# A change to a kernel

A Trainium2 kernel in Tile for eight cores. Each change is traced through the code before it is run; then its result is given, and at the end why.

## The reference

~~~python
import numpy as np
import jax
import jax.numpy as jnp
def _softmax(x, axis=-1):
    return jax.nn.softmax(x, axis=axis)
def _gelu(x):
    return jax.nn.gelu(x, approximate=True)
def _silu(x):
    return jax.nn.silu(x)
def _sigmoid(x):
    return jax.nn.sigmoid(x)
def _layernorm(x, axis=-1, eps=1e-05):
    m = jnp.mean(x, axis=axis, keepdims=True)
    v = jnp.var(x, axis=axis, keepdims=True)
    return (x - m) / jnp.sqrt(v + eps)
def _scatter_add(tgt, idx, src, axis=0):
    return tgt.at[idx].add(src)
def _segment_sum(src, seg, n):
    return jax.ops.segment_sum(src, seg, n)
kernel_name = 'mk_sandwich_d1_jaxref_r2_826f98'
def setup_float32(seed: int=0):
    np.random.seed(seed)
    _w = jnp.asarray
    def _L0_attn_setup():
        import math
        import jax, jax.numpy as jnp
        import numpy as np
        N_HEAD = 16
        STEP_DIM = 4
        def _make_mask(T):
            m = jnp.tril(jnp.ones((T, T), dtype=jnp.float32))
            cols = jnp.arange(T)
            keep_col = cols % STEP_DIM != STEP_DIM - 1
            return m * keep_col[None, :].astype(jnp.float32)
        key = jax.random.key(0)
        ks = jax.random.split(key, 9)
        B, T, C = (2, 1024, 512)
        s = 1.0 / math.sqrt(C)
        return {'x': jax.random.normal(ks[0], (B, T, C), dtype=jnp.float32), 'Wq': jax.random.normal(ks[1], (C, C), dtype=jnp.float32) * s, 'bq': jnp.zeros((C,), dtype=jnp.float32), 'Wk': jax.random.normal(ks[2], (C, C), dtype=jnp.float32) * s, 'bk': jnp.zeros((C,), dtype=jnp.float32), 'Wv': jax.random.normal(ks[3], (C, C), dtype=jnp.float32) * s, 'bv': jnp.zeros((C,), dtype=jnp.float32), 'Wp': jax.random.normal(ks[4], (C, C), dtype=jnp.float32) * s, 'bp': jnp.zeros((C,), dtype=jnp.float32)}
    _L0_attn_in = _L0_attn_setup()
    def _L0_ffn_setup():
        import jax, jax.numpy as jnp
        import numpy as np
        NUM_OPS, B, T, D = (8, 8, 256, 512)
        key = jax.random.key(0)
        k1, k2, k3, k4 = jax.random.split(key, 4)
        x = jax.random.normal(k1, (B, T, D), dtype=jnp.float32)
        W = jax.random.normal(k2, (NUM_OPS, D, D), dtype=jnp.float32) * 0.02
        b = jnp.zeros((NUM_OPS, D), dtype=jnp.float32)
        logits = 0.001 * jax.random.normal(k3, (NUM_OPS,), dtype=jnp.float32)
        u = jax.random.uniform(k4, (NUM_OPS,), dtype=jnp.float32, minval=1e-06, maxval=1.0 - 1e-06)
        return {'x': x, 'W': W, 'b': b, 'logits': logits, 'u': u}
    _L0_ffn_in = _L0_ffn_setup()
    _d = {'L0_attn_x': _L0_attn_in['x'], 'L0_attn_Wq': _L0_attn_in['Wq'], 'L0_attn_bq': _L0_attn_in['bq'], 'L0_attn_Wk': _L0_attn_in['Wk'], 'L0_attn_bk': _L0_attn_in['bk'], 'L0_attn_Wv': _L0_attn_in['Wv'], 'L0_attn_bv': _L0_attn_in['bv'], 'L0_attn_Wp': _L0_attn_in['Wp'], 'L0_attn_bp': _L0_attn_in['bp'], 'L0_ffn_W': _L0_ffn_in['W'], 'L0_ffn_b': _L0_ffn_in['b'], 'L0_ffn_logits': _L0_ffn_in['logits'], 'L0_ffn_u': _L0_ffn_in['u']}
    _x0 = _d['L0_attn_x']
    _d['L0_attn_x'] = jax.random.normal(jax.random.fold_in(jax.random.key(0), 1), (4, 2048, 512), dtype=_x0.dtype)
    del _x0
    return _d
def reference_float32(L0_attn_x, L0_attn_Wq, L0_attn_bq, L0_attn_Wk, L0_attn_bk, L0_attn_Wv, L0_attn_bv, L0_attn_Wp, L0_attn_bp, L0_ffn_W, L0_ffn_b, L0_ffn_logits, L0_ffn_u):
    def _L0_attn_ref(x, Wq, bq, Wk, bk, Wv, bv, Wp, bp):
        import math
        import jax, jax.numpy as jnp
        import numpy as np
        N_HEAD = 16
        STEP_DIM = 4
        def _make_mask(T):
            m = jnp.tril(jnp.ones((T, T), dtype=jnp.float32))
            cols = jnp.arange(T)
            keep_col = cols % STEP_DIM != STEP_DIM - 1
            return m * keep_col[None, :].astype(jnp.float32)
        B, T, C = x.shape
        H = N_HEAD
        D = C // H
        def heads(y):
            return y.reshape(B, T, H, D).transpose(0, 2, 1, 3)
        q = heads(x @ Wq + bq)
        k = heads(x @ Wk + bk)
        v = heads(x @ Wv + bv)
        att = jnp.einsum('bhtd,bhsd->bhts', q, k) * (1.0 / math.sqrt(D))
        mask = _make_mask(T)
        att = jnp.where(mask[None, None, :, :] == 0, -jnp.inf, att)
        att = jax.nn.softmax(att, axis=-1)
        y = jnp.einsum('bhts,bhsd->bhtd', att, v)
        y = y.transpose(0, 2, 1, 3).reshape(B, T, C)
        return y @ Wp + bp
    def _L0_ffn_ref(x, W, b, logits, u):
        import jax, jax.numpy as jnp
        import numpy as np
        NUM_OPS, B, T, D = (8, 8, 256, 512)
        gumbel = -jnp.log(-jnp.log(u))
        idx = jnp.argmax(jax.nn.log_softmax(logits) + gumbel)
        out = jnp.einsum('btd,de->bte', x, W[idx]) + b[idx]
        return out
    x = L0_attn_x
    x = x + _layernorm(_L0_attn_ref(_layernorm(x, axis=-1), L0_attn_Wq, L0_attn_bq, L0_attn_Wk, L0_attn_bk, L0_attn_Wv, L0_attn_bv, L0_attn_Wp, L0_attn_bp), axis=-1)
    x = x + _layernorm(_L0_ffn_ref(_layernorm(x, axis=-1), L0_ffn_W, L0_ffn_b, L0_ffn_logits, L0_ffn_u), axis=-1)
    return x
_drawn_inputs = setup_float32
def setup_float32(seed=0):
    import zlib
    import numpy as np
    out = dict(_drawn_inputs(seed))
    spreads = {'L0_attn_bq': (0.0, 0.1),
     'L0_attn_bk': (0.0, 0.1),
     'L0_attn_bv': (0.0, 0.1),
     'L0_attn_bp': (0.0, 0.1),
     'L0_ffn_b': (0.0, 0.1)}
    factors = {}
    for name, (base, spread) in spreads.items():
        noise = np.random.default_rng([zlib.crc32(name.encode()), seed]).standard_normal(out[name].shape)
        drawn = base * np.exp(spread * noise) if base else spread * noise
        out[name] = jnp.asarray(drawn.astype(out[name].dtype))
    for name, factor in factors.items():
        out[name] = (out[name] * factor).astype(out[name].dtype)
    return out
def setup_inputs():
    return {k: jnp.asarray(v).astype(jnp.bfloat16) for k, v in setup_float32(0).items()}
def reference(**inputs):
    out = reference_float32(**{k: v.astype(jnp.float32) for k, v in inputs.items()})
    return jax.tree.map(lambda v: v.astype(jnp.bfloat16), out)
~~~

## The kernel

This version passes the check below.

~~~python
import numpy as np
import concourse.bass as bass
import concourse.tile as tile
from concourse import mybir
from concourse.libnrt import PhysicalAddress, get_dma_mask_from_physical, logical_to_physical_core_id
BF = mybir.dt.bfloat16
F32 = mybir.dt.float32
ACT = mybir.ActivationFunctionType
OP = mybir.AluOpType
PSUM = bass.MemoryType.PSUM
NCORE = 8
D = 512
NH = 16
HD = 32
NCH = 4
CU = 64
QC = 256
KC = 384
EPS = 1e-5
SCALE = 1.0 / float(np.sqrt(HD))
DIAG = [(0, 256), (84, 172), (168, 88)]
BAND = 88
NP = 8
LAG = 2
def input_shard_spec():
    return {"L0_attn_x": (("core_a", "core_b"), None, None)}
def _key_time(p, i, key):
    j, w = divmod(key, 128)
    own = w // 64 == i
    u, r = divmod(64 * j + w % 64, 3)
    return 8 * u + 4 * (p if own else 1 - p) + r
def _mask_table():
    out = np.zeros((2, 128, 2, 3, BAND), np.float32)
    for p in range(2):
        for i in range(2):
            for j in range(3):
                for k in range(128):
                    t_key = _key_time(p, i, 128 * j + k)
                    for q in range(BAND):
                        uq, r = divmod(DIAG[j][0] + q, 4)
                        out[p, k, i, j, q] = float(t_key <= 8 * uq + 4 * p + r)
    return out
def _row_order():
    out = np.zeros((128, 128), np.float32)
    for u in range(32):
        for r in range(4):
            out[4 * u + r, 64 * (r % 2) + 32 * (r // 2) + u] = 1.0
    return out
def kernel(tc, ins, outs):
    nc = tc.nc
    x, out = ins["L0_attn_x"], outs[0]
    pid = nc.partition_id()
    par = pid % 2
    mask_dram = nc.inline_tensor(_mask_table().reshape(2, 128, 6 * BAND), name="causal_masks")
    perm_dram = nc.inline_tensor(_row_order(), name="row_order")
    ident_dram = nc.inline_tensor(np.eye(128, dtype=np.float32), name="ident128")
    ctx = []
    def pool(name, bufs=1, space=None):
        cm = tc.tile_pool(name=name, bufs=bufs, space=space) if space else tc.tile_pool(name=name, bufs=bufs)
        p = cm.__enter__()
        ctx.append(cm)
        return p
    const = pool("const")
    big = pool("big")
    work = pool("work", 2)
    xpool = pool("xpool", 5)
    xnpool = pool("xnpool", 8)
    small = pool("small", 6)
    ppool = pool("ppool", NP)
    ps_s = pool("ps_s", 3, PSUM)
    ps_pv = pool("ps_pv", 1, PSUM)
    ps_m = pool("ps_m", 1, PSUM)
    xo_d = x[0].rearrange("(c u h s k) d -> h c s u (k d)", c=NCH, u=CU, h=2, s=2, k=2)
    x_own = [big.tile([128, 2, D], BF, name=f"x_own{c}") for c in range(NCH)]
    def load_own(c, eng):
        for s in range(2):
            eng.dma_start(
                out=x_own[c][64 * s : 64 * s + 64].rearrange("p k d -> p (k d)"),
                in_=xo_d[bass.ds(par, 1), c, s].rearrange("o u e -> (o u) e"),
            )
    w_sb = {}
    def load_w(n, eng):
        w_sb[n] = const.tile([128, 4, D], BF, name=f"w_{n}")
        eng.dma_start(out=w_sb[n][:], in_=ins[f"L0_attn_W{n}"].rearrange("(a p) e -> p a e", p=128))
    ident_f = const.tile([128, 128], F32, name="ident_f")
    ident = const.tile([128, 128], BF, name="ident")
    perm = const.tile([128, 128], BF, name="perm")
    masks = const.tile([128, 2, 3, BAND], BF, name="masks")
    bq = const.tile([128, 4], BF, name="bq")
    bk = const.tile([128, 4], BF, name="bk")
    bvc = const.tile([128, 4], BF, name="bvc")
    bp = const.tile([128, D], BF, name="bp")
    bpr = const.tile([1, D], BF, name="bpr")
    nc.vector.memset(bp[:], 0.0)
    def load_half(c, s, eng):
        eng.dma_start(
            out=x_own[c][64 * s : 64 * s + 64].rearrange("p k d -> p (k d)"),
            in_=xo_d[bass.ds(par, 1), c, s].rearrange("o u e -> (o u) e"),
        )
    load_half(0, 0, nc.sync)
    load_half(0, 1, nc.scalar)
    nc.gpsimd.dma_start(out=ident[:], in_=ident_dram[:, :])
    load_half(1, 0, nc.scalar)
    load_w("k", nc.sync)
    nc.scalar.preload_act_table_set("natural_log_exp_and_others")
    load_half(1, 1, nc.sync)
    with nc.allow_non_contiguous_dma("bias columns"):
        nc.sync.dma_start(out=bk[:], in_=ins["L0_attn_bk"].rearrange("(a p) -> p a", p=128))
        load_w("v", nc.sync)
        load_w("q", nc.sync)
        nc.sync.dma_start(out=bq[:], in_=ins["L0_attn_bq"].rearrange("(a p) -> p a", p=128))
        for c in (2, 3):
            load_own(c, nc.sync)
        load_w("p", nc.sync)
        nc.sync.dma_start(out=bvc[:], in_=ins["L0_attn_bv"].rearrange("(a p) -> p a", p=128))
    nc.sync.dma_start(out=bpr[:], in_=ins["L0_attn_bp"][:].unsqueeze(0))
    lg = small.tile([1, 8], BF, name="lg")
    uu = small.tile([1, 8], BF, name="uu")
    nc.gpsimd.dma_start(out=masks[:].rearrange("p i j q -> p (i j q)"), in_=mask_dram[bass.ds(par, 1)].rearrange("o p e -> (o p) e"))
    nc.gpsimd.dma_start(out=lg[:], in_=ins["L0_ffn_logits"][:].unsqueeze(0))
    nc.gpsimd.dma_start(out=uu[:], in_=ins["L0_ffn_u"][:].unsqueeze(0))
    nc.gpsimd.dma_start(out=perm[:], in_=perm_dram[:, :])
    epst = const.tile([128, 1], F32, name="epst")
    nc.vector.memset(epst[:], EPS)
    w_f = const.tile([128, 4, D], BF, name="w_f")
    b_f = const.tile([128, D], BF, name="b_f")
    bfr = const.tile([1, D], BF, name="bfr")
    row0 = const.tile([128, 128], BF, name="row0")
    nc.vector.memset(row0[:], 0.0)
    nc.vector.memset(row0[0:1, :], 1.0)
    nc.vector.memset(b_f[:], 0.0)
    sel = {n: const.tile([1, 8], F32, name=f"sel_{n}") for n in ("l1", "l2", "sh", "ex", "sc0", "score", "m8")}
    sel1 = {n: const.tile([1, 1], F32, name=f"sel_{n}") for n in ("mx", "se", "lse")}
    i8 = const.tile([1, 8], mybir.dt.uint32, name="i8")
    i8i = const.tile([1, 8], mybir.dt.int32, name="i8i")
    def select_a():
        nc.scalar.activation(sel["l1"][:], uu[:], ACT.Ln)
        nc.scalar.activation(sel["l2"][:], sel["l1"][:], ACT.Ln, scale=-1.0)
        nc.vector.reduce_max(sel1["mx"][:], lg[:], axis=mybir.AxisListType.X)
        nc.vector.tensor_scalar(sel["sh"][:], lg[:], sel1["mx"][:], None, OP.subtract)
    def select_b():
        nc.scalar.activation(sel["ex"][:], sel["sh"][:], ACT.Exp, accum_out=sel1["se"][:])
        nc.scalar.activation(sel1["lse"][:], sel1["se"][:], ACT.Ln)
    def select_c():
        nc.vector.tensor_scalar(sel["sc0"][:], sel["sh"][:], sel1["lse"][:], None, OP.subtract)
        nc.vector.tensor_tensor(sel["score"][:], sel["sc0"][:], sel["l2"][:], OP.subtract)
        nc.vector.max_with_indices(sel["m8"][:], i8[:], sel["score"][:])
        nc.vector.tensor_copy(i8i[:], i8[:])
        _, vals = nc.values_load_multi_w_load_instructions(i8i[0:1, 0:1], engines=[mybir.EngineType.SP], min_val=0, max_val=7, skip_runtime_bounds_check_because="an index of the eight scores")
        idx = vals[0]
        nc.sync.dma_start(out=w_f[:], in_=ins["L0_ffn_W"][bass.ds(idx, 1)].rearrange("o (a p) e -> p (o a) e", p=128))
        nc.sync.dma_start(out=bfr[:], in_=ins["L0_ffn_b"][bass.ds(idx, 1)])
    def value_bias(ptile):
        for a in range(4):
            nc.tensor.matmul(ptile[0:1, :], bvc[:, a : a + 1], w_sb["p"][:, a], start=a == 0, stop=a == 3)
        nc.vector.tensor_tensor(bpr[:], ptile[0:1, :], bpr[:], OP.add)
    def center(w, row, brow, a):
        v = w[:, a] if a < 4 else brow[:]
        n = 128 if a < 4 else 1
        st = small.tile([128, 6], F32, name="st")
        mv = small.tile([128, 2], F32, name="mvc")
        nc.vector.bn_stats(st[0:n], v)
        nc.vector.bn_aggr(mv[0:n], st[0:n])
        nc.vector.tensor_scalar(v if a < 4 else row[0:1, :], v, mv[0:n, 0:1], None, OP.subtract)
    pow_c = const.tile([128, 4], F32, name="pow_c")
    nc.gpsimd.memset(pow_c[:], -0.5)
    def rstd_of(mv, n, on_act):
        r = small.tile([128, n], F32, name="rs%d" % n)
        if on_act:
            l = small.tile([128, n], F32, name="rl%d" % n)
            nc.scalar.activation(l[:], mv[:, :, 1], ACT.Ln, bias=epst[:])
            nc.scalar.activation(r[:], l[:], ACT.Exp, scale=-0.5)
        else:
            e = small.tile([128, n], F32, name="re%d" % n)
            nc.gpsimd.tensor_scalar(e[:], mv[:, :, 1], EPS, None, OP.add)
            nc.gpsimd.tensor_tensor(r[:], e[:], pow_c[:, 0:n], OP.pow)
        return r
    def stats(mv, i, v):
        st = small.tile([128, 6], F32, name="st")
        nc.vector.bn_stats(st[:], v)
        nc.vector.bn_aggr(mv[:, i], st[:])
    NB = NCH // 2
    xTo = [big.tile([128, 4, 3 * CU], BF, name=f"xTo{c}") for c in range(NCH)]
    xTd = [big.tile([128, 4, CU], BF, name=f"xTd{c}") for c in range(NCH)]
    QTC = [[big.tile([128, QC], BF, name=f"QT{c}_{g}") for g in range(4)] for c in range(NCH)]
    KTC = [big.tile([128, 12, 2, 64], BF, name=f"KT{c}") for c in range(NCH)]
    KS = [big.tile([128, 12 * 64], BF, name=f"KS{c}") for c in range(NCH)]
    KR = [big.tile([128, 12 * 64], BF, name=f"KR{c}") for c in range(NCH)]
    VB = [big.tile([128, 2, 3, NH, HD + 1], BF, name=f"V{b}") for b in range(NB)]
    yT = [big.tile([128, 4, QC], BF, name=f"yT{c}") for c in range(NCH)]
    def KT(c, g, j):
        return KTC[c][:, 3 * g + j].rearrange("p h w -> p (h w)")
    def place_keys(c, half, src):
        nc.vector.tensor_copy(KTC[c][:, :, half], src.rearrange("p (t w) -> p t w", w=64))
    def QT(c, g):
        return QTC[c][g][:]
    def V(c, j):
        return VB[c // 2][:, c % 2, j]
    Y = [big.tile([128, 2, 4, 4 * HD], BF, name=f"Y{c % 2}") for c in range(2)]
    pd = [[[big.tile([128, 2, 512], BF, name=f"pd{t}_{i}_{k}") for k in range(2)] for i in range(2)] for t in range(2)]
    recs = big.tile([128, 16, 8], F32, name="recs")
    for b in range(NB):
        nc.gpsimd.memset(VB[b][:, :, :, :, HD : HD + 1], 1.0)
    for i in range(2):
        for k in range(2):
            nc.gpsimd.memset(pd[0][i][k][:, :, 0 : DIAG[1][0]], 0.0)
            nc.gpsimd.memset(pd[1][i][k][:, :, 128 : DIAG[2][0]], 0.0)
    yT = [big.tile([128, 4, QC], BF, name=f"yT{c}") for c in range(NCH)]
    def copy_on(eng, dst, src):
        if eng == "act":
            nc.scalar.copy(dst, src)
        else:
            nc.vector.tensor_copy(dst, src)
    def transpose_to(xns, dests, ptile, engs):
        for i, xn in enumerate(xns):
            ptb = ptile[:].bitcast(BF)[:, D * i : D * i + D].rearrange("p (a r) -> p a r", a=4)
            for a in range(4):
                nc.tensor.transpose(ptb[:, a], xn[:, 128 * a : 128 * a + 128], ident[:])
        for i, ds in enumerate(dests):
            ptb = ptile[:].bitcast(BF)[:, D * i : D * i + D].rearrange("p (a r) -> p a r", a=4)
            for k, ((lo, n), dst) in enumerate(ds):
                src = ptb[:, :, lo : lo + n]
                if len(dst.shape) == 4:
                    src = src.rearrange("p a (s u) -> p a s u", s=dst.shape[2])
                copy_on(engs[(i + k) % len(engs)], dst, src)
    def mps_pro():
        t = ps_s.tile([128, 2, 512], F32, name="S")
        return t[:, 0]
    def mps_small():
        t = ps_m.tile([128, 512], F32, name="M")
        return t[:]
    def ln_dests(b):
        jobs = []
        for i in range(2):
            kv = xTo[2 * b + i][:].rearrange("p a (u r) -> p a r u", r=3)
            jobs.append((x_own[2 * b + i][:, 0], [((0, 128), kv[:, :, 0:3:2])]))
            jobs.append((x_own[2 * b + i][:, 1], [((0, 64), kv[:, :, 1]), ((64, 64), xTd[2 * b + i][:])]))
        return jobs
    class Rows:
        def __init__(self, b, lo, hi, on_act, mps, engs):
            self.part = ln_dests(b)[lo:hi]
            self.on_act, self.mps, self.engs = on_act, mps, engs
        def stats(self):
            n = len(self.part)
            self.mv = small.tile([128, n, 2], F32, name="mvx%d" % n)
            for i in range(n):
                stats(self.mv, i, self.part[i][0])
            self.rstd = rstd_of(self.mv, n, self.on_act)
        def norm(self):
            self.xns = []
            for i, (v, _) in enumerate(self.part):
                xn = xnpool.tile([128, D], BF, name="xn")
                nc.vector.tensor_scalar(xn[:], v, self.mv[:, i, 0:1], self.rstd[:, i : i + 1], OP.subtract, OP.mult)
                self.xns.append(xn)
        def turn(self):
            transpose_to(self.xns, [d for _, d in self.part], self.mps(), self.engs)
    def evict_bias(dst, src, bias, on_act):
        if on_act:
            nc.scalar.activation(dst, src, ACT.Identity, bias=bias)
        else:
            nc.vector.tensor_tensor(dst, src, bias.to_broadcast(dst.shape), OP.add)
    def keys_of(c, g, mps, on_act=False):
        cols = slice(128 * g, 128 * g + 128)
        pk = mps()
        for a in range(4):
            nc.tensor.matmul(pk[:, 0 : 3 * CU], w_sb["k"][:, a, cols], xTo[c][:, a], start=a == 0, stop=a == 3)
        evict_bias(KS[c][:, 192 * g : 192 * g + 192], pk[:, 0 : 3 * CU], bk[:, g : g + 1], on_act)
    def queries_of(c, g, mps, on_act=False):
        cols = slice(128 * g, 128 * g + 128)
        pq = mps()
        pq4 = pq[:, 0:QC].rearrange("p (u r) -> p u r", r=4)
        for a in range(4):
            nc.tensor.matmul(pq4[:, :, 0:3], w_sb["q"][:, a, cols], xTo[c][:, a].rearrange("p (u r) -> p u r", r=3), start=a == 0, stop=a == 3, skip_group_check=True)
            nc.tensor.matmul(pq4[:, :, 3], w_sb["q"][:, a, cols], xTd[c][:, a], start=False, stop=a == 3, skip_group_check=True)
        evict_bias(QTC[c][g][:], pq[:, 0:QC], bq[:, g : g + 1], on_act)
    def vals_of(b, j, mps, engs):
        pv = mps()
        for a in range(4):
            for i in range(2):
                nc.tensor.matmul(
                    pv[64 * i : 64 * i + 64, 0:D], xTo[2 * b + i][:, a, 64 * j : 64 * j + 64], w_sb["v"][:, a],
                    start=a == 0, stop=a == 3, skip_group_check=True)
        for i in range(2):
            rows = slice(64 * i, 64 * i + 64)
            copy_on(engs[i], VB[b][rows, i, j, :, 0:HD], pv[rows, 0:D].rearrange("p (h d) -> p h d", h=NH))
    def quad_steps(c):
        full = [(kc, j, 0) for kc in range(c) for j in range(3)]
        steps = [[(c, 1, DIAG[1][0]), (c, 0, 0)], [(c, 2, DIAG[2][0])] + full[:1]]
        full = full[1:]
        while full:
            steps.append(full[:2])
            full = full[2:]
        return steps
    turn = [0, 0]
    def scores(c, g, step):
        st = [ps_s.tile([128, 2, 512], F32, name="S") for _ in range(2)]
        for i, (kc, j, q0) in enumerate(step):
            for h in range(4):
                rows = slice(32 * h, 32 * h + 32)
                nc.tensor.matmul(
                    st[h // 2][:, h % 2, QC * i + q0 : QC * i + QC], KT(kc, g, j)[rows], QT(c, g)[rows, q0:QC],
                    start=True, stop=True, skip_group_check=True,
                )
        lo, hi = step[0][2], QC * len(step)
        if lo:
            t = 0 if step[0][1] == 1 else 1
            pts = pd[t][turn[t] % 2]
            turn[t] += 1
        else:
            pts = [ppool.tile([128, 2, 512], BF, name="P") for _ in range(2)]
        for k in range(2):
            nc.scalar.activation(pts[k][:, :, lo:hi], st[k][:, :, lo:hi], ACT.Exp, scale=SCALE)
        for k in range(2):
            for i, (kc, j, q0) in enumerate(step):
                if kc == c:
                    o = QC * i + q0
                    nc.gpsimd.tensor_tensor(
                        pts[k][:, :, o : o + BAND], pts[k][:, :, o : o + BAND],
                        masks[:, c % 2, j].unsqueeze(1).to_broadcast([128, 2, BAND]), OP.mult,
                    )
        return pts
    def values(g, step, pts, acc, first, last):
        for i, (kc, j, q0) in enumerate(step):
            for h in range(4):
                for b in range(q0 // 128, 2):
                    nc.tensor.matmul(
                        acc[:, b, h], pts[h // 2][:, h % 2, QC * i + 128 * b : QC * i + 128 * b + 128], V(kc, j)[:, 4 * g + h],
                        start=first and i == 0 and h == 0 and b == 0, stop=last and i == len(step) - 1, skip_group_check=True,
                    )
    def normalise(c, g, acc):
        rec = recs[:, 4 * c + g].rearrange("p (b h) -> p b h", b=2)
        nc.vector.reciprocal(rec, acc[:, :, :, HD])
        nc.vector.tensor_tensor(
            Y[c % 2][:, :, g].rearrange("p b (h d) -> p b h d", h=4), acc[:, :, :, 0:HD],
            rec.unsqueeze(3).to_broadcast([128, 2, 4, HD]), OP.mult)
    def turn_group(c, g, ptile):
        p2 = ptile[:, 0:QC].rearrange("p (b r) -> p b r", b=2)
        for b in range(2):
            nc.tensor.matmul(p2[:, b], Y[c % 2][:, b, g], perm[:], start=True, stop=True, skip_group_check=True)
        nc.vector.tensor_copy(
            yT[c][:, g].rearrange("p (z b u) -> p b z u", z=4, b=2), p2.rearrange("p b (z u) -> p b z u", z=4))
    def turn_y(c, b, ptile, eng="dve"):
        p4 = ptile.rearrange("p (g r) -> p g r", g=4)
        for g in range(4):
            nc.tensor.matmul(p4[:, g], Y[c % 2][:, b, g], perm[:], start=True, stop=True, skip_group_check=True)
        copy_on(
            eng, yT[c][:].rearrange("p g (z u) -> p g z u", z=4)[:, :, :, 32 * b : 32 * b + 32],
            p4.rearrange("p g (z u) -> p g z u", z=4))
    o_sb = x_own
    junk = work.tile([128, D], BF, name="junk")
    class Tail:
        def __init__(self, c, k, on_act):
            self.c, self.k, self.on_act = c, k, on_act
        def rest(self, v):
            mv = small.tile([128, 1, 2], F32, name="mvt")
            stats(mv, 0, v)
            return mv, rstd_of(mv, 1, self.on_act)
        def take(self, p):
            if not self.on_act:
                t = xpool.tile([128, D], F32, name="t")
                self.t = t[:]
                nc.vector.tensor_copy(self.t, p)
                _, self.rstd = self.rest(self.t)
                return
            self.t = p
            sq = small.tile([128, 1], F32, name="sq")
            r = small.tile([128, 1], F32, name="rl1")
            self.rstd = small.tile([128, 1], F32, name="rs1")
            nc.scalar.activation(junk[:], p, ACT.Square, accum_out=sq[:])
            nc.scalar.activation(r[:], sq[:], ACT.Ln, bias=epst[:], scale=1.0 / D)
            nc.scalar.activation(self.rstd[:], r[:], ACT.Exp, scale=-0.5)
        def proj(self):
            c, k = self.c, self.k
            y4 = yT[c][:].rearrange("p g (k e) -> p g k e", k=2)
            pp = mps_pro() if self.on_act else mps_small()
            nc.tensor.matmul(pp, row0[:], bp[:], start=True, stop=False)
            if self.on_act:
                self.pp = pp
                for g in range(3):
                    nc.tensor.matmul(pp, y4[:, g, k], w_sb["p"][:, g], start=False, stop=False)
                return
            for g in range(4):
                nc.tensor.matmul(pp, y4[:, g, k], w_sb["p"][:, g], start=False, stop=g == 3)
            self.take(pp)
        def proj_last(self):
            y4 = yT[self.c][:].rearrange("p g (k e) -> p g k e", k=2)
            nc.tensor.matmul(self.pp, y4[:, 3, self.k], w_sb["p"][:, 3], start=False, stop=True)
            self.take(self.pp)
        def add(self):
            self.x1 = x1 = xpool.tile([128, D], F32, name="x1")
            nc.vector.scalar_tensor_tensor(x1[:], self.t, self.rstd[:], x_own[self.c][:, self.k], OP.mult, OP.add)
            self.mv, self.rstd = self.rest(x1[:])
        def norm(self):
            self.xn = xn = xnpool.tile([128, D], BF, name="xn")
            nc.vector.tensor_scalar(xn[:], self.x1[:], self.mv[:, 0, 0:1], self.rstd[:], OP.subtract, OP.mult)
        def turn(self):
            self.xnT = work.tile([128, 4, 128], BF, name="xnT")
            transpose_to([self.xn], [[((0, 128), self.xnT[:])]], mps_pro() if self.on_act else mps_small(), ["act" if self.on_act else "dve"])
        def ffn(self):
            pf = mps_pro() if self.on_act else mps_small()
            nc.tensor.matmul(pf, row0[:], b_f[:], start=True, stop=False)
            for a in range(4):
                nc.tensor.matmul(pf, self.xnT[:, a], w_f[:, a], start=False, stop=a == 3)
            self.take(pf)
        def out(self):
            nc.vector.scalar_tensor_tensor(o_sb[self.c][:, self.k], self.t, self.rstd[:], self.x1[:], OP.mult, OP.add)
    recv = [nc.dram_tensor(f"recv{c}", [NCORE // 2, CU, 2, 2, 2 * D], BF) for c in range(NCH)]
    out_v = out.rearrange("b (c u h s k) d -> c b u h s (k d)", c=NCH, u=CU, h=2, s=2, k=2)
    with tc.collective(replica_groups=[list(range(8))], shared_outs=[r[:, :, :, :, :] for r in recv] + [t[:] for t in KR + VB], sems=NCH + 1 + NCH + NB) as cc:
        def partner(arm):
            rank = arm.logical % 8
            phys = logical_to_physical_core_id(arm.logical - rank + (rank ^ 1), arm.node_id_4, trn_type="TRN2")
            return PhysicalAddress.from_phys(phys), get_dma_mask_from_physical(arm.pa.phys, phys), get_dma_mask_from_physical(phys, arm.pa.phys)
        def k_sem(c):
            return cc.sems[NCH + 1 + c]
        def v_sem(b):
            return cc.sems[NCH + 1 + NCH + b]
        def send_keys(c):
            for arm in tc.SwitchCoreId([mybir.EngineType.Pool], n=512):
                pa, m, _ = partner(arm)
                cc.remote_dma(KR[c][:], KS[c][:], remote_sem=k_sem(c), pid=pa.pnc, routing_id=pa.rid, dma_engine_mask=m)
            place_keys(c, c % 2, KS[c][:])
        def send_values(b):
            for arm in tc.SwitchCoreId([mybir.EngineType.Pool], n=512):
                pa, m, _ = partner(arm)
                for i in range(2):
                    mine, there = slice(64 * i, 64 * i + 64), slice(64 - 64 * i, 128 - 64 * i)
                    cc.remote_dma(VB[b][there, i], VB[b][mine, i], remote_sem=v_sem(b), pid=pa.pnc, routing_id=pa.rid, dma_engine_mask=m)
        def wait_keys(c):
            for arm in tc.SwitchCoreId([mybir.EngineType.Pool], n=512):
                _, _, m = partner(arm)
                cc.wait_entry_barrier(synchronizes=[])
                cc.wait_inc(k_sem(c), m.bit_count(), acquire=[KR[c][:]])
            place_keys(c, 1 - c % 2, KR[c][:])
        def wait_values(b):
            for arm in tc.SwitchCoreId([mybir.EngineType.Pool], n=512):
                _, _, m = partner(arm)
                cc.wait_entry_barrier(synchronizes=[])
                cc.wait_inc(v_sem(b), 2 * m.bit_count(), acquire=[VB[b][:]])
        def send(c, ks=slice(0, 2), sem=None):
            sem = cc.sems[c if sem is None else sem]
            lo, hi = ks.start * D, ks.stop * D
            for arm in tc.SwitchCoreId([mybir.EngineType.Pool], n=512):
                rank = arm.logical % 8
                base = arm.logical - rank
                node = arm.node_id_4
                dst = logical_to_physical_core_id(base, node, trn_type="TRN2")
                pa = PhysicalAddress.from_phys(dst)
                if rank != 0:
                    m = get_dma_mask_from_physical(arm.pa.phys, dst)
                    for s in range(2):
                        cc.remote_dma(
                            recv[c][rank // 2, :, rank % 2, s, lo:hi],
                            o_sb[c][64 * s : 64 * s + 64, ks].rearrange("p k d -> p (k d)"),
                            remote_sem=sem, pid=pa.pnc, routing_id=pa.rid, dma_engine_mask=m,
                        )
        def receive(c, ks=slice(0, 2), sem=None):
            sem = cc.sems[c if sem is None else sem]
            lo, hi = ks.start * D, ks.stop * D
            for arm in tc.SwitchCoreId([mybir.EngineType.Pool], n=512):
                rank = arm.logical % 8
                base = arm.logical - rank
                node = arm.node_id_4
                dst = logical_to_physical_core_id(base, node, trn_type="TRN2")
                if rank == 0:
                    cc.wait_entry_barrier(synchronizes=[])
                    total = 0
                    for r in range(1, NCORE):
                        src = logical_to_physical_core_id(base + r, node, trn_type="TRN2")
                        total += 2 * get_dma_mask_from_physical(src, dst).bit_count()
                    cc.wait_inc(sem, total, acquire=[recv[c][:, :, :, :, lo:hi]])
        def store(c, ks=slice(0, 2), own=True):
            lo, hi = ks.start * D, ks.stop * D
            if own:
                for s in range(2):
                    nc.sync.dma_start(
                        out=recv[c][0, :, 0, s, lo:hi], in_=o_sb[c][64 * s : 64 * s + 64, ks].rearrange("p k d -> p (k d)"))
                return
            for arm in tc.SwitchCoreId([mybir.EngineType.SP], n=512):
                if arm.logical % 8:
                    continue
                if hi - lo == 2 * D:
                    nc.sync.dma_start(
                        out=out_v[c].rearrange("b u h s e -> b (u h s e)"),
                        in_=recv[c][:, :, :, :, :].rearrange("b u h s e -> b (u h s e)"))
                else:
                    for b in range(2):
                        nc.sync.dma_start(
                            out=out_v[c][2 * b : 2 * b + 2, :, :, :, lo:hi].rearrange("b u h s e -> b (u h s) e"),
                            in_=recv[c][2 * b : 2 * b + 2, :, :, :, lo:hi].rearrange("b u h s e -> b (u h s) e"))
        def mps_alt():
            alt[0] += 1
            return mps_small() if alt[0] % 2 else mps_pro()
        alt = [0]
        def K(c, g):
            return lambda: keys_of(c, g, [mps_pro, mps_alt, mps_small, mps_small][c], c == 0 and g % 2 == 0)
        def Q(c, g):
            early = c == 0 or (c == 1 and g == 0)
            return lambda: queries_of(c, g, mps_pro if c == 0 and g == 0 else mps_alt if c < 2 else mps_small, early)
        def VV(b, j):
            return lambda: vals_of(b, j, mps_small if b or j == 0 else mps_pro, ("dve", "dve") if b else ("dve", "act"))
        def YT(c, b):
            return lambda: turn_y(c, b, mps_small())
        def CW(a):
            return lambda: center(w_sb["p"], bp, bpr, a)
        def CF(a):
            return lambda: center(w_f, b_f, bfr, a)
        R0 = [Rows(0, i, i + 1, True, mps_pro, ["act"]) for i in range(4)]
        R1 = [Rows(1, lo, lo + 2, True, mps_small, ["dve"]) for lo in (0, 2)]
        T = [[Tail(c, k, c == 3) for k in range(2)] for c in range(NCH)]
        def SD(c):
            def f():
                send(c)
                store(c)
            return f
        def RV(c):
            def f():
                receive(c)
                store(c, own=False)
            return f
        def TG(g):
            return lambda: turn_group(3, g, mps_small())
        def SK(c):
            return lambda: send_keys(c)
        beside = {
            0: [
                [Q(0, 1), K(1, 0), select_a],
                [K(1, 1), lambda: wait_values(0)],
                [Q(0, 2), K(1, 2), select_b],
                [K(1, 3), SK(1)],
                [Q(0, 3), R1[0].stats, select_c],
                [Q(1, 0), R1[0].norm],
                [R1[0].turn],
                [Q(1, 1), lambda: wait_keys(1)],
            ],
            1: [
                [K(2, 0), R1[1].stats],
                [K(2, 1), R1[1].norm],
                [Q(1, 2), R1[1].turn],
                [K(2, 2), lambda: value_bias(mps_small())],
                [K(2, 3), CW(0)],
                [Q(1, 3), SK(2), CW(1)],
                [VV(1, 0), CW(2)],
                [VV(1, 1), CW(3)],
                [VV(1, 2), lambda: send_values(1), CW(4)],
                [Q(2, 0), CF(0)],
                [YT(0, 0), CF(1), lambda: wait_keys(2)],
                [YT(0, 1), CF(2), lambda: wait_values(1)],
            ],
            2: [
                [CF(3)],
                [T[0][0].proj],
                [Q(2, 1), T[0][0].add, CF(4)],
                [T[0][1].proj, T[0][0].norm],
                [T[0][1].add],
                [YT(1, 0), T[0][1].norm],
                [Q(2, 2)],
                [T[0][0].turn],
                [YT(1, 1)],
                [T[0][0].ffn],
                [Q(2, 3), T[0][0].out],
                [T[0][1].turn],
                [K(3, 0)],
                [T[0][1].ffn],
                [K(3, 1), T[0][1].out, SD(0)],
                [K(3, 2)],
                [K(3, 3), SK(3)],
                [T[1][0].proj],
                [Q(3, 0), T[1][0].add],
                [T[1][1].proj, T[1][0].norm, lambda: wait_keys(3)],
            ],
            3: [
                [T[1][1].add],
                [T[1][1].norm],
                [Q(3, 1)],
                [T[1][0].turn, RV(0)],
                [T[1][0].ffn],
                [T[1][1].turn, T[1][0].out],
                [YT(2, 0)],
                [YT(2, 1)],
                [Q(3, 2)],
                [T[1][1].ffn],
                [T[2][0].proj, T[1][1].out, SD(1)],
                [T[2][1].proj, T[2][0].add],
                [T[2][0].norm, T[2][1].add],
                [Q(3, 3), T[2][1].norm],
                [T[2][0].turn],
                [T[2][1].turn],
                [T[2][0].ffn],
                [T[2][1].ffn, T[2][0].out],
                [TG(0), T[2][1].out, SD(2)],
                [TG(1), RV(1)],
                [],
                [],
                [],
                [TG(2)],
            ],
        }
        E = mybir.EngineType
        with tc.manual_schedule(engines={E.PE, E.Activation, E.DVE, E.Pool}):
            warm_at = [mps_small()]
            def keep_warm(n):
                for _ in range(n):
                    nc.tensor.matmul(warm_at[0], row0[:], bp[:], start=True, stop=True, skip_group_check=True)
            keep_warm(11)
            R0[0].stats()
            R0[1].stats()
            R0[0].norm()
            R0[1].norm()
            R0[0].turn()
            keep_warm(2)
            R0[1].turn()
            keep_warm(4)
            R0[2].stats()
            R0[3].stats()
            for g in range(4):
                K(0, g)()
            R0[2].norm()
            R0[3].norm()
            R0[2].turn()
            send_keys(0)
            R0[3].turn()
            Q(0, 0)()
            VV(0, 0)()
            VV(0, 1)()
            wait_keys(0)
            VV(0, 2)()
            send_values(0)
            pending = []
            def flush(n):
                for _ in range(n):
                    if not pending:
                        return
                    c, g, step, pts, q, first, last = pending.pop(0)
                    if first:
                        q["acc"] = ps_pv.tile([128, 2, 4, HD + 1], F32, name="acc")
                    values(g, step, pts, q["acc"], first, last)
                    if last:
                        normalise(c, g, q["acc"])
            for c in range(NCH):
                rounds = []
                for g in range(4):
                    steps = quad_steps(c)
                    q = {}
                    for i, step in enumerate(steps):
                        rounds.append((c, g, step, q, i == 0, i == len(steps) - 1))
                for r, (c_, g, step, q, first, last) in enumerate(rounds):
                    pts = scores(c, g, step)
                    pending.append((c, g, step, pts, q, first, last))
                    n = len(pending) - LAG
                    if n > 0 and not (pending[0][5] and len(pending) < LAG + 2):
                        flush(min(n, 2))
                    for f in beside[c][r]:
                        f()
            flush(len(pending) - 1)
            for k in range(2):
                T[3][k].proj()
            flush(1)
            warm_at[0] = mps_pro()
            keep_warm(2)
            turn_group(3, 3, mps_small())
            for k in range(2):
                T[3][k].proj_last()
            RV(2)()
            keep_warm(8)
            for k in range(2):
                T[3][k].add()
            for k in range(2):
                T[3][k].norm()
                T[3][k].turn()
                keep_warm(3)
            for k in range(2):
                T[3][k].ffn()
            for k in range(2):
                T[3][k].out()
                send(3, slice(k, k + 1), 3 + k)
                store(3, slice(k, k + 1))
            for k in range(2):
                receive(3, slice(k, k + 1), 3 + k)
                store(3, slice(k, k + 1), own=False)
    for cm in reversed(ctx):
        cm.__exit__(None, None, None)
~~~

## The check

Each version is built for the chip and then run in the instruction-level simulator with its race detector on. The run must end, and the outputs must be finite and agree with the reference within bounds. A version can fail by a data race, a semaphore race, a deadlock, NaN or inf, wrong values, a read of memory that it has not written, or a refusal by the build. The simulator fills memory that was never written with NaN and refuses most reads of bytes that still belong to an earlier tile. Tile gives a tile its slot at its first write; tiles of one tag take their slots in the order in which the code first writes them, while other ready work may be reordered; a deadlock over slots is found when the kernel is built.

## Change 1, to the kernel above

~~~diff
--- before.py
+++ after.py
@@ -20,6 +20,8 @@
 SCALE = 1.0 / float(np.sqrt(HD))
 DIAG = [(0, 256), (84, 172), (168, 88)]
 BAND = 88
+TILES = (1, 0, 2)
+NEVER = -1e30
 NP = 8
 LAG = 2
 def input_shard_spec():
@@ -33,12 +35,12 @@
     out = np.zeros((2, 128, 2, 3, BAND), np.float32)
     for p in range(2):
         for i in range(2):
-            for j in range(3):
+            for n, j in enumerate(TILES):
                 for k in range(128):
                     t_key = _key_time(p, i, 128 * j + k)
                     for q in range(BAND):
                         uq, r = divmod(DIAG[j][0] + q, 4)
-                        out[p, k, i, j, q] = float(t_key <= 8 * uq + 4 * p + r)
+                        out[p, k, i, n, q] = 0.0 if t_key <= 8 * uq + 4 * p + r else NEVER
     return out
 def _row_order():
     out = np.zeros((128, 128), np.float32)
@@ -213,11 +215,11 @@
             nc.vector.tensor_copy(dst, src)
     def transpose_to(xns, dests, ptile, engs):
         for i, xn in enumerate(xns):
-            ptb = ptile[:].bitcast(BF)[:, D * i : D * i + D].rearrange("p (a r) -> p a r", a=4)
+            ptb = ptile.bitcast(BF)[:, D * i : D * i + D].rearrange("p (a r) -> p a r", a=4)
             for a in range(4):
                 nc.tensor.transpose(ptb[:, a], xn[:, 128 * a : 128 * a + 128], ident[:])
         for i, ds in enumerate(dests):
-            ptb = ptile[:].bitcast(BF)[:, D * i : D * i + D].rearrange("p (a r) -> p a r", a=4)
+            ptb = ptile.bitcast(BF)[:, D * i : D * i + D].rearrange("p (a r) -> p a r", a=4)
             for k, ((lo, n), dst) in enumerate(ds):
                 src = ptb[:, :, lo : lo + n]
                 if len(dst.shape) == 4:
@@ -226,9 +228,14 @@
     def mps_pro():
         t = ps_s.tile([128, 2, 512], F32, name="S")
         return t[:, 0]
+    bank = ps_m.tile([128, 512], F32, name="M")
+    halves = [0]
     def mps_small():
-        t = ps_m.tile([128, 512], F32, name="M")
-        return t[:]
+        return bank[:]
+    def mps_half():
+        halves[0] += 1
+        i = halves[0] % 2
+        return bank[:, 256 * i : 256 * i + 256]
     def ln_dests(b):
         jobs = []
         for i in range(2):
@@ -299,9 +306,15 @@
                 rows = slice(32 * h, 32 * h + 32)
                 nc.tensor.matmul(
                     st[h // 2][:, h % 2, QC * i + q0 : QC * i + QC], KT(kc, g, j)[rows], QT(c, g)[rows, q0:QC],
-                    start=True, stop=True, skip_group_check=True,
+                    start=i == 0, stop=True, skip_group_check=True,
                 )
         lo, hi = step[0][2], QC * len(step)
+        late = [n for n, (kc, j, _) in enumerate(step) if kc == c]
+        for h in range(4 if late else 0):
+            gap = QC * (len(step) - 1) + step[-1][2] - lo if len(late) == 2 else BAND
+            band = st[h // 2][:, h % 2, lo : lo + gap * len(late)].rearrange("p (n w) -> p n w", n=len(late))[:, :, 0:BAND]
+            n0 = TILES.index(step[0][1])
+            nc.tensor.matmul(band, ident[:], masks[:, c % 2, n0 : n0 + len(late)], start=False, stop=True, skip_group_check=True)
         if lo:
             t = 0 if step[0][1] == 1 else 1
             pts = pd[t][turn[t] % 2]
@@ -310,14 +323,6 @@
             pts = [ppool.tile([128, 2, 512], BF, name="P") for _ in range(2)]
         for k in range(2):
             nc.scalar.activation(pts[k][:, :, lo:hi], st[k][:, :, lo:hi], ACT.Exp, scale=SCALE)
-        for k in range(2):
-            for i, (kc, j, q0) in enumerate(step):
-                if kc == c:
-                    o = QC * i + q0
-                    nc.gpsimd.tensor_tensor(
-                        pts[k][:, :, o : o + BAND], pts[k][:, :, o : o + BAND],
-                        masks[:, c % 2, j].unsqueeze(1).to_broadcast([128, 2, BAND]), OP.mult,
-                    )
         return pts
     def values(g, step, pts, acc, first, last):
         for i, (kc, j, q0) in enumerate(step):
@@ -488,17 +493,13 @@
                         nc.sync.dma_start(
                             out=out_v[c][2 * b : 2 * b + 2, :, :, :, lo:hi].rearrange("b u h s e -> b (u h s) e"),
                             in_=recv[c][2 * b : 2 * b + 2, :, :, :, lo:hi].rearrange("b u h s e -> b (u h s) e"))
-        def mps_alt():
-            alt[0] += 1
-            return mps_small() if alt[0] % 2 else mps_pro()
-        alt = [0]
         def K(c, g):
-            return lambda: keys_of(c, g, [mps_pro, mps_alt, mps_small, mps_small][c], c == 0 and g % 2 == 0)
+            return lambda: keys_of(c, g, mps_half if c else mps_pro, c == 0 and g % 2 == 0)
         def Q(c, g):
             early = c == 0 or (c == 1 and g == 0)
-            return lambda: queries_of(c, g, mps_pro if c == 0 and g == 0 else mps_alt if c < 2 else mps_small, early)
+            return lambda: queries_of(c, g, mps_half if c or g else mps_pro, early)
         def VV(b, j):
-            return lambda: vals_of(b, j, mps_small if b or j == 0 else mps_pro, ("dve", "dve") if b else ("dve", "act"))
+            return lambda: vals_of(b, j, mps_small if b or j == 0 else mps_pro, ("dve", "act"))
         def YT(c, b):
             return lambda: turn_y(c, b, mps_small())
         def CW(a):
@@ -506,7 +507,7 @@
         def CF(a):
             return lambda: center(w_f, b_f, bfr, a)
         R0 = [Rows(0, i, i + 1, True, mps_pro, ["act"]) for i in range(4)]
-        R1 = [Rows(1, lo, lo + 2, True, mps_small, ["dve"]) for lo in (0, 2)]
+        R1 = [Rows(1, i, i + 1, True, mps_half, ["dve"]) for i in range(4)]
         T = [[Tail(c, k, c == 3) for k in range(2)] for c in range(NCH)]
         def SD(c):
             def f():
@@ -519,7 +520,7 @@
                 store(c, own=False)
             return f
         def TG(g):
-            return lambda: turn_group(3, g, mps_small())
+            return lambda: turn_group(3, g, mps_half())
         def SK(c):
             return lambda: send_keys(c)
         beside = {
@@ -527,28 +528,28 @@
                 [Q(0, 1), K(1, 0), select_a],
                 [K(1, 1), lambda: wait_values(0)],
                 [Q(0, 2), K(1, 2), select_b],
-                [K(1, 3), SK(1)],
-                [Q(0, 3), R1[0].stats, select_c],
-                [Q(1, 0), R1[0].norm],
-                [R1[0].turn],
-                [Q(1, 1), lambda: wait_keys(1)],
+                [K(1, 3), SK(1), R1[0].stats],
+                [Q(0, 3), R1[0].norm, select_c],
+                [Q(1, 0), R1[1].stats],
+                [R1[0].turn, R1[1].norm],
+                [R1[1].turn, lambda: wait_keys(1), R1[2].stats],
             ],
             1: [
-                [K(2, 0), R1[1].stats],
-                [K(2, 1), R1[1].norm],
-                [Q(1, 2), R1[1].turn],
+                [Q(1, 1), R1[2].norm],
+                [K(2, 0), R1[3].stats],
+                [K(2, 1), R1[2].turn, R1[3].norm],
+                [Q(1, 2), R1[3].turn],
                 [K(2, 2), lambda: value_bias(mps_small())],
-                [K(2, 3), CW(0)],
-                [Q(1, 3), SK(2), CW(1)],
+                [K(2, 3), SK(2), CW(0)],
+                [Q(1, 3), CW(1)],
                 [VV(1, 0), CW(2)],
                 [VV(1, 1), CW(3)],
                 [VV(1, 2), lambda: send_values(1), CW(4)],
-                [Q(2, 0), CF(0)],
-                [YT(0, 0), CF(1), lambda: wait_keys(2)],
-                [YT(0, 1), CF(2), lambda: wait_values(1)],
+                [Q(2, 0), YT(0, 0), CF(0), lambda: wait_keys(2)],
+                [YT(0, 1), CF(1), lambda: wait_values(1)],
             ],
             2: [
-                [CF(3)],
+                [CF(2), CF(3)],
                 [T[0][0].proj],
                 [Q(2, 1), T[0][0].add, CF(4)],
                 [T[0][1].proj, T[0][0].norm],
~~~

### Trace

1. The diff in order.
 - `TILES`/`NEVER`: the mask table becomes additive (0 or -1e30), stored in tile order 1, 0, 2.
 - `transpose_to`: `ptile.bitcast` replaces `ptile[:].bitcast`.
 - `ps_m`: one tile `bank` for the whole kernel; `mps_half` hands out 256 fp32 columns of it in turn.
 - `scores`: `start=i == 0`, and four mask matmuls into the `S` banks; the gpsimd multiplies go.
 - `K`, `Q`, `TG`, `R1` take halves; `VV(1, j)` evicts on DVE and ACT; `mps_alt` goes.
 - `R1` becomes four single-row `Rows`; the `beside` rows for c=0, 1 and 2 move.

2. Mask geometry. First step of a group: `[(c,1,84),(c,0,0)]`. `lo`=84, `hi`=512, `late`=[0,1], `gap` = 256+0-84 = 172. The slice is columns 84:428, viewed as 2 by 172 and cut to 88, so columns 84:172 and 256:344. `n0 = TILES.index(1)` = 0, so entries 0 and 1 are j=1 and j=0, whose first queries are 84 and 0. Second step: `lo`=168, one late item, `gap`=88, columns 168:256, entry 2, j=2. For c=3 a later step such as `full[:2]` has `late` empty, so `range(0)` never evaluates the band. These are the ranges that the removed multiply covered.

3. Does `start=False` for i=1 add to stale scores? Bank `h % 2` of `st[h // 2]` belongs to one head. The i=0 matmul has `start=True` with 128 output partitions. The Trainium skill's PSUM page says this clears the bits of the whole 2 KiB bank on the quadrants written. Columns 256:512 then have clear bits, and i=1 overwrites them. The bits of both ranges are set when the mask matmul arrives, so it adds. Every band column lies in 84:512 (or 168:256) and was written by then. Had i=1 kept `start=True`, it would have cleared the bits of band 0 and lost those scores; `start=i == 0` prevents that.

4. Operand check of the mask matmul. `ident` is bf16 [128,128] in SBUF and `masks[:, c % 2, n0:...]` is bf16 [128, n, 88]; the output is fp32 [128, n, 88] in one bank, 176 columns at most. The product is the mask itself. -1e30 is finite in bf16, the sum is finite, and Exp at scale 0.177 gives 0. No row is wholly masked by more than the old table did, since the comparison is the same, so the denominators stay positive. `masks` is written by the gpsimd DMA with a cast, a GpSimd-queue feature, and Tile orders the PE read behind it.

5. Do the score matmuls (row tile 32h) and the mask matmul (all 128 rows) collide in one bank? The warning concerns different row tiles running at once. The mask matmul needs row group h, where the same bank's scores stream, so it is not a disjoint row tile that can run beside them. The TensorE page states that matmuls start and complete in program order. i=0 and i=1 of one head share a row group. No conflict follows from the lines.

6. Removed multiplies. Exp writes `pts[k][:, :, lo:hi]`, and PE reads it in `values` as before. Zeros in `pd[0]` columns 0:84 and `pd[1]` columns 128:168 still come from the memsets; Exp never touches them. `values` starts at block `q0 // 128`: 0 for j=1, 1 for j=2. All bytes read are written.

7. Half bank: may DVE read one half while PE fills the other? That would be a same-bank collision. Both halves belong to one tile, and Tile serialises any same-bank pair of two engines within a tensor. First trips: `Q(0,1)` takes half 1 and ACT evicts it; `K(1,0)` takes half 0. Its matmuls wait for the ACT read, and its DVE eviction waits for those matmuls, so ACT and DVE reads are ordered through PE too. In `vals_of` the two reads use partitions 0:64 and 64:128, which are different quadrants.

8. Can `start=True` in one half break an open group in the other? `keys_of`, `queries_of`, `vals_of`, `proj` of c<3, `ffn` and `value_bias` each issue all their matmuls consecutively under the manual schedule. No group in `bank` is open when the next of these calls begins. Clearing bits leaves data in place. `queries_of` first clears at a=0 on lanes 0:3, then overwrites lane 3 onto clear bits. The groups split by `proj_last` sit in `S` tiles.

9. Sizes in a half: keys 192, queries 256, `turn_group` 256 columns. One row transposed is 512 bf16, which is 256 fp32 words, and `D * i` is 0 because each `R1` has one row. `mps_small` and `t[:, 0]` already hand over access patterns, so `bitcast` is called on the same kind of object; the half's offset of 256 words is element aligned.

10. Moved work, producer against consumer. Chunk 2's `xTo` is filled by `R1[0].turn` (c=0, r6) and `R1[1].turn` (r7); `K(2,0)` is at c=1 r1. Chunk 3's turns are at r2 and r3; `VV(1,0)` is at r7. c=1 has three steps a group: `Q(1,1)` at r0 precedes g=1 at r3, `Q(1,2)` at r3 precedes r6, `Q(1,3)` at r6 precedes r9. `Q(2,0)` at r10 precedes c=2. The row count is 12, and 8 for c=0. `YT(0,0)` and `YT(0,1)` at r10 and r11 read `Y[0]` before c=2 overwrites it. `value_bias` at r4 precedes `CW(0)` at r5; `CF(4)` at c=2 r2 precedes `ffn` at r9.

11. Communication and slots. Pool order remains `SK(1)`, `wait_keys(1)`, `SK(2)`, `send_values(1)`, `wait_keys(2)`, `wait_values(1)`, each send behind its producers (`K(2,3)` then `SK(2)` in one row), the same on every core. Tags `mvx1`, `rs1`, `rl1` have six slots; at most two rows are between stats and norm at once. `ps_m` has one tile in one slot, so no slot is awaited. `ps_s` loses users; at the end it holds two open projections and the warm tile, three slots.

12. Weighing. The riskiest new access is the mask matmul accumulating with `start=False` on top of two score writes; `start=i == 0` with the bank-wide clear closes it. The half-bank sharing comes next, closed by bank-level tracking inside one tile. No fault stands; the forecast is a pass, with residual doubt over mixed row-tile sizes in one bank.

Verdict before the run: it passes the check (chance of passing: 84 in 100).

### Result

The version passed the check.

## Why change 1 passed

A near version gave wrong values:

~~~text
AssertionError: relative error 7.559441e-02 > 2e-2
assert 0.07559440734460106 < 0.02
~~~

From that version to this one:

~~~diff
--- before.py
+++ after.py
@@ -307,5 +307,5 @@
                 nc.tensor.matmul(
                     st[h // 2][:, h % 2, QC * i + q0 : QC * i + QC], KT(kc, g, j)[rows], QT(c, g)[rows, q0:QC],
-                    start=True, stop=True, skip_group_check=True,
+                    start=i == 0, stop=True, skip_group_check=True,
                 )
         lo, hi = step[0][2], QC * len(step)
~~~

The change could most easily have broken in the `S` banks. One bank, `st[h // 2][:, h % 2]`, takes the scores of two key tiles, and then a mask matmul with `start=False` must add to both bands. The Trainium skill's PSUM page states the rule: a first matmul clears the written-bits of the whole 2 KiB bank on the quadrants it writes, and a later matmul without the flag adds where the bit is set and overwrites where it is clear.

With `start=i == 0`, the i=0 matmul clears the bank once. The i=1 matmul finds columns 256:512 clear, so it overwrites and sets them. Both bands, 84:172 and 256:344, then carry set bits, and the mask adds.

The near version differs only in `start=True`. Its i=1 matmul clears the bits of columns 84:256 again. The mask then overwrites band 84:172 with 0 or -1e30, so kept keys get exp(0) = 1 in place of their true weight. The second step's band 168:256 is lost in the same way when `full[:1]` supplies an i=1 tile. Everything stays finite, which fits `relative error 7.559441e-02 > 2e-2`.

On a chip. No chip run of this version is shown, and a pass in the simulator leaves that open.

The trace in hindsight. The forecast was right. Step 3 decided it, and it named the very failure that the near version shows: i=1 with `start=True` "would have cleared the bits of band 0 and lost those scores".

Step 2 holds: recounted, 84+172 = 256, so the two bands are columns 84:172 and 256:344. Step 8's claim that the calls working in `bank` "each issue all their matmuls consecutively" also holds.

Step 11 holds at "at most two rows are between stats and norm at once", but it leaves out that `Tail` takes `rs1`, and for c=3 `rl1`, from the same slots; the first `Tail` runs in c=2, after the last `R1` norm at c=1 r2, so its count of rows stands.

Step 5 closed on "No conflict follows from the lines"; the run settles it for the checker only.

To carry over. When a matmul is added to accumulate onto scores that several matmuls wrote into one PSUM bank on the same quadrants, check that only the first of them carries the start flag, because each start clears the written-bits of the whole bank on its quadrants.
